# A change to a kernel

A Trainium2 kernel in raw Bass for eight cores. Each change is traced through the code before it is run; then its result is given, and at the end why.

## The inputs

From the reference program:

~~~python
kernel_name = 'mk_sandwich_d1_jaxref_2048_fb4429'
def setup_inputs(seed: int = 0):
    np.random.seed(seed)
    _w = jnp.asarray
    def _L0_attn_setup():
        import jax, jax.numpy as jnp
        import numpy as np
        DIM = 2048
        HEADS = 32
        WINDOW = 8
        B = 4
        N = 197
        def _local_mask(w, n):
            i = jnp.arange(n)[:, None]
            j = jnp.arange(n)[None, :]
            d = jnp.abs(i - j).astype(jnp.float32)
            in_win = (j >= i - w) & (j < i + w)
            return jnp.where(in_win, (w - d / 2.0) / w, 0.0)
        key = jax.random.key(seed)
        k1, k2, k3, k4 = jax.random.split(key, 4)
        x = jax.random.normal(k1, (B, N, DIM), dtype=jnp.float32)
        qkv_w = jax.random.normal(k2, (3 * DIM, DIM), dtype=jnp.float32) * 0.02
        proj_w = jax.random.normal(k3, (DIM, DIM), dtype=jnp.float32) * 0.02
        proj_b = jax.random.normal(k4, (DIM,), dtype=jnp.float32) * 0.02
        return {'x': x, 'qkv_w': qkv_w, 'proj_w': proj_w, 'proj_b': proj_b}
    _L0_attn_in = _L0_attn_setup()
    def _L0_ffn_setup():
        import jax, jax.numpy as jnp
        import numpy as np
        D_IN = 2048
        D_OUT = 2048
        EPS = 1e-05
        key = jax.random.key(seed)
        k_x, k_w = jax.random.split(key)
        x = jax.random.normal(k_x, (8, 2048, D_IN), dtype=jnp.float32)
        weight = jax.random.normal(k_w, (D_OUT, D_IN), dtype=jnp.float32)
        gamma = jnp.ones((D_OUT,), dtype=jnp.float32)
        beta = jnp.zeros((D_OUT,), dtype=jnp.float32)
        ln_weight = jnp.ones((D_IN,), dtype=jnp.float32)
        ln_bias = jnp.zeros((D_IN,), dtype=jnp.float32)
        return {'x': x, 'weight': weight, 'gamma': gamma, 'beta': beta, 'ln_weight': ln_weight, 'ln_bias': ln_bias}
    _L0_ffn_in = _L0_ffn_setup()
    _d = {
        "L0_attn_x": _L0_attn_in["x"],
        "L0_attn_qkv_w": _L0_attn_in["qkv_w"],
        "L0_attn_proj_w": _L0_attn_in["proj_w"],
        "L0_attn_proj_b": _L0_attn_in["proj_b"],
        "L0_ffn_weight": _L0_ffn_in["weight"],
        "L0_ffn_gamma": _L0_ffn_in["gamma"],
        "L0_ffn_beta": _L0_ffn_in["beta"],
        "L0_ffn_ln_weight": _L0_ffn_in["ln_weight"],
        "L0_ffn_ln_bias": _L0_ffn_in["ln_bias"],
    }
    _x0 = _d["L0_attn_x"]
    _d["L0_attn_x"] = jax.random.normal(jax.random.fold_in(jax.random.key(seed), 1), (1, 8192, 2048), dtype=_x0.dtype)
    del _x0
    return _d
~~~

## The kernel

This version passes the check below. Parts that the changes do not touch are left out, as marked.

~~~python
import numpy as np
import ml_dtypes
import concourse.bass as bass
import concourse.mybir as mybir
# ... lines 5 to 10 stand in the diff
D = 2048
HD = 64
NCORES = 8
OWN = 1024
HALO = 8
NT = 8
TOK = 1152
KWIN = 144
TOKQ = 1056
SW = NT * 2 * KWIN
NEG = -1.0e30
EPS = 1e-5
SEQ = 8192
NB = 512
HALFW = 8 * NB
FULLW = 16 * NB
class Count:
    def __init__(self, nc, name):
        self.sem = nc.alloc_semaphore(name)
        self.n = 0
    def on(self, inst):
        self.n += 1
        inst.then_inc(self.sem, 1)
        return self.n
def build_program():
    nc = bass.Bass("TRN2", target_bir_lowering=False)
    x_hbm = nc.dram_tensor("x_shard", [OWN + 2 * HALO, D], F32, kind="ExternalInput").ap()
# ... lines 38 to 40 left out
    ffn_wt = nc.dram_tensor("ffn_wt", [D, D], F32, kind="ExternalInput").ap()
    bias_bc = nc.dram_tensor("bias_bc", [3, 128, D], F32, kind="ExternalInput").ap()
    lnwb_bc = nc.dram_tensor("lnwb_bc", [2, 128, D], BF16, kind="ExternalInput").ap()
    masks = nc.dram_tensor("masks", [2, 128, SW], BF16, kind="ExternalInput").ap()
    ident_in = nc.dram_tensor("ident", [128, 128], BF16, kind="ExternalInput").ap()
    y_hbm = nc.dram_tensor("y_scratch", [OWN, D], F32, kind="Internal").ap()
    sc_scr = nc.dram_tensor("sc_scr", [1], F32, kind="Internal").ap()
    out_hbm = nc.dram_tensor("out", [OWN, D], F32, kind="ExternalOutput").ap()
    def sem(name):
        return nc.alloc_semaphore(name)
    def wblock(w, ng, hh):
        return w.rearrange("(k pp) o -> pp k o", pp=128)[:, hh * 8:(hh + 1) * 8, ng * NB:(ng + 1) * NB]
    ident = nc.alloc_sbuf_tensor("identb", [128, 128], BF16)
    stats = nc.alloc_sbuf_tensor("stats", [128, 80], F32)
    scalev = nc.alloc_sbuf_tensor("scalev", [128, 1], F32)
    nhalf = nc.alloc_sbuf_tensor("nhalf", [128, 1], F32)
    accD = nc.alloc_sbuf_tensor("accD", [128, 32], F32)
    def st(par, i):
        return stats[:, par * 8 + i:par * 8 + i + 1]
    ident_in_sem = sem("ident_in")
    zeroed = sem("zeroed")
    def vec_stats(v, own, pars, sums, sq_done, sq_base, var_ready):
        last = 0
        for par, source in zip(pars, sums):
            last = own.on(v.reduce_sum(st(par, 0), source, axis=AX.X))
        v.wait_ge(own.sem, last)
        for par in pars:
            last = own.on(v.tensor_scalar(st(par, 2), st(par, 0), 1.0 / D, None, ALU.mult))
        v.wait_ge(own.sem, last)
        for par in pars:
            own.on(v.tensor_mul(st(par, 3), st(par, 2), st(par, 2)))
        for i, par in enumerate(pars):
            v.wait_ge(sq_done, sq_base + i + 1)
            last = own.on(v.tensor_scalar(st(par, 4), st(par, 1), 1.0 / D, None, ALU.mult))
        v.wait_ge(own.sem, last)
        for par in pars:
            v.tensor_scalar(st(par, 4), st(par, 4), st(par, 3), EPS, ALU.subtract, ALU.add).then_inc(var_ready, 1)
    def act_rstd(s, own, pars, var_ready, var_base, rstd_ready):
        last = 0
        for i, par in enumerate(pars):
            s.wait_ge(var_ready, var_base + i + 1)
            last = own.on(s.activation(st(par, 3), st(par, 4), AF.Ln))
# ... lines 83 to 90 stand in the diff
                           nc.sbuf_tensor("VTOK", [128, 9 * D], BF16))
    QT, KT, VTOK = qt_cm.__enter__(), kt_cm.__enter__(), vt_cm.__enter__()
    with (
        nc.sbuf_tensor("xbuf", [128, 3 * D], F32) as xbuf,
        nc.sbuf_tensor("lnbf", [128, 3 * D], BF16) as lnbf,
        nc.sbuf_tensor("sqdump", [128, 3 * D], F32) as sqdump,
        nc.psum_tensor([128, 1024], BF16) as tpa0,
        nc.psum_tensor([128, 1024], BF16) as tpa1,
        nc.Block() as blk,
    ):
# ... lines 101 to 104 left out
        x_in = [sem(f"x_in{u}") for u in range(9)]
        halo_zero = sem("halo_zero")
        sq_done = sem("a_sq_done")
        var_ready = sem("a_var_ready")
        rstd_ready = sem("a_rstd_ready")
        applied = sem("a_applied")
        half_tr = sem("a_half_transposed")
        ev_v = sem("a_evacuated_v")
        ev_s = sem("a_evacuated_s")
        v_own = Count(nc, "a_v_own")
        s_own = Count(nc, "a_s_own")
# ... lines 116 to 121 left out
        def evac(u, half):
            src = tpa[half][:].rearrange("p (k c) -> p k c", c=128)
            return [(lnT3[:, half * 8:(half + 1) * 8, do:do + wd], src[:, :, so:so + wd]) for so, do, wd in pieces(u)]
        @blk.gpsimd
        def _(g):
            g.memset(lnT3[:, :, 1040:TOK], 0.0).then_inc(zeroed, 1)
            g.memset(nhalf[:], -0.5).then_inc(zeroed, 1)
            g.memset(xbuf[:, 0:D], 0.0).then_inc(halo_zero, 1)
        @blk.sync
        def _(q):
            q.dma_start(out=ident[:], in_=ident_in).then_inc(ident_in_sem, 16)
            q.wait_ge(halo_zero, 1)
            q.dma_start(out=xbuf[0:8, 0:D], in_=x_hbm[0:8, :]).then_inc(x_in[0], 16)
            q.dma_start(out=xbuf[64:72, 0:D], in_=x_hbm[OWN + HALO:OWN + 2 * HALO, :]).then_inc(x_in[0], 16)
            for u in range(1, 9):
                if prev_in_slot[u] is not None:
                    q.wait_ge(applied, prev_in_slot[u] + 1)
                    q.wait_ge(sq_done, prev_in_slot[u] + 1)
                q.dma_start(out=xs(u), in_=x_hbm[HALO + 128 * (u - 1):HALO + 128 * u, :]).then_inc(x_in[u], 16)
        @blk.scalar
        def _(s):
            s.wait_ge(zeroed, 2)
            s.wait_ge(halo_zero, 1)
            for us in groups:
                for u in us:
                    s.wait_ge(x_in[u], 32 if u == 0 else 16)
                    s.activation(sqdump[:, slot_of[u] * D:(slot_of[u] + 1) * D], xs(u), AF.Square,
                                 accum_out=st(slot_of[u], 1)).then_inc(sq_done, 1)
                act_rstd(s, s_own, [slot_of[u] for u in us], var_ready, us[0], rstd_ready)
                for u in us:
                    s.wait_ge(half_tr, 2 * u + 2)
                    for dst, src in evac(u, 1):
                        last = s.copy(dst, src)
                    last.then_inc(ev_s, 1)
        @blk.vector
        def _(v):
            v.wait_ge(zeroed, 2)
            v.wait_ge(halo_zero, 1)
            for us in groups:
                for u in us:
                    v.wait_ge(x_in[u], 32 if u == 0 else 16)
                vec_stats(v, v_own, [slot_of[u] for u in us], [xs(u) for u in us], sq_done, us[0], var_ready)
                for u in us:
                    if prev_in_slot[u] is not None:
                        v.wait_ge(half_tr, 2 * prev_in_slot[u] + 2)
# ... lines 167 to 174 left out
        def _(t):
            t.wait_ge(ident_in_sem, 16)
            for u in range(9):
                t.wait_ge(applied, u + 1)
                for half in range(2):
                    if u:
                        t.wait_ge(ev_v if half == 0 else ev_s, u)
                    for k8 in range(8):
                        kc = half * 8 + k8
                        last = t.transpose(tpa[half][:, k8 * 128:(k8 + 1) * 128],
                                           ls(u)[:, kc * 128:(kc + 1) * 128], ident[:])
                    last.then_inc(half_tr, 1)
    with (
        nc.sbuf_tensor("wstage", [128, 2 * D], F32) as wstage,
        nc.sbuf_tensor("wbf", [128, 2 * D], BF16) as wbf,
        nc.psum_tensor([128, 512], F32) as qk0,
        nc.psum_tensor([128, 512], F32) as qk1,
        nc.psum_tensor([128, 512], F32) as qk2,
        nc.psum_tensor([128, 512], F32) as qk3,
        nc.psum_tensor([128, 512], F32) as qk4,
        nc.psum_tensor([128, 512], F32) as qk5,
# ... lines 196 to 198 left out
        w_in = [sem("qk_w_in0"), sem("qk_w_in1")]
        cast = sem("qk_cast")
        strip_mm = sem("qk_strip_mm")
        ev_v = sem("qk_evacuated_v")
        ev_s = sem("qk_evacuated_s")
# ... lines 204 to 210 left out
        def _(q):
            for m in range(32):
                if m >= 2:
                    q.wait_ge(cast, m - 1)
                q.dma_start(out=wstage[:, (m % 2) * D:(m % 2 + 1) * D],
                            in_=qk_strips[m].rearrange("p k c -> p (k c)")).then_inc(w_in[m % 2], 16)
        @blk.vector
        def _(v):
            for m in range(32):
                par = m % 2
                v.wait_ge(w_in[par], 16 * (m // 2 + 1))
                if m >= 2:
                    v.wait_ge(strip_mm, m - 1)
                v.tensor_copy(wbf[:, par * D:(par + 1) * D], wstage[:, par * D:(par + 1) * D]).then_inc(cast, 1)
                v.wait_ge(strip_mm, m + 1)
                for dst, src in strip(m)[0::2]:
                    last = v.tensor_copy(dst, src)
                last.then_inc(ev_v, 1)
        @blk.scalar
        def _(s):
            for m in range(32):
                s.wait_ge(strip_mm, m + 1)
                dst, src = strip(m)[1]
                s.copy(dst, src).then_inc(ev_s, 1)
# ... lines 235 to 257 left out
        w_in = [sem("v_w_in0"), sem("v_w_in1")]
        cast = sem("v_cast")
        tile_mm = sem("v_tile_mm")
        ev_v = sem("v_evacuated_v")
        ev_s = sem("v_evacuated_s")
# ... lines 263 to 266 left out
        def _(q):
            for i in range(8):
                if i >= 2:
                    q.wait_ge(cast, i - 1)
                q.dma_start(out=vstage[:, (i % 2) * HALFW:(i % 2 + 1) * HALFW],
                            in_=wblock(v_w, i // 2, i % 2)).then_inc(w_in[i % 2], 16)
# ... lines 273 to 286 left out
        def _(s):
            for ng in range(4):
                for vt in range(1, 9, 2):
                    s.wait_ge(tile_mm, 9 * ng + vt + 1)
                    dst, src = vtile(9 * ng + vt)
                    s.copy(dst, src).then_inc(ev_s, 1)
# ... lines 293 to 308 left out
    with (
# ... lines 310 to 317 left out
        nc.psum_tensor([128, 512], F32) as sp3,
        nc.psum_tensor([128, 1024], BF16) as tpc0,
        nc.psum_tensor([128, 1024], BF16) as tpc1,
        nc.psum_tensor([128, 512], F32) as oc0,
        nc.psum_tensor([128, 512], F32) as oc1,
        nc.Block() as blk,
    ):
# ... lines 325 to 341 left out
        v_own = Count(nc, "att_v_own")
# ... lines 343 to 353 left out
        def _(t):
            for k in range(18):
                if k >= 2:
# ... lines 357 to 370 left out
                    for g4 in range(4):
# ... lines 372 to 384 left out
                        last.then_inc(o_mm, 1)
# ... lines 386 to 396 left out
        def _(v):
            v.wait_ge(mask_in, 32)
            for k in range(17):
                if k >= 1:
                    ph = k - 1
                    v.wait_ge(biased, 8 * ph + 8)
                    v.reduce_max(negmx(ph), tap3(ph), axis=AX.X, negate=True).then_inc(maxed, 1)
                    v.wait_ge(exped, ph + 1)
                    done = v_own.on(v.reduce_sum(negmx(ph), tap3(ph), axis=AX.X))
                    v.wait_ge(v_own.sem, done)
                    v.reciprocal(rccol(ph), negmx(ph)).then_inc(recip, 1)
                if k < 16:
# ... lines 409 to 411 left out
                    for i, (h2, b) in enumerate(units):
# ... lines 413 to 416 left out
        @blk.gpsimd
        def _(g):
# ... lines 419 to 439 left out
        @blk.scalar
        def _(s):
            for k in range(18):
                if k >= 2:
                    ph = k - 2
                    for g4 in range(4):
# ... lines 446 to 449 left out
                        s.copy(ptbuf[:, g4 * 1024:g4 * 1024 + 512], tbanks[g4 % 2][:, 0:512])
                        s.copy(ptbuf[0:16, g4 * 1024 + 512:g4 * 1024 + 1024],
                               tbanks[g4 % 2][0:16, 512:1024]).then_inc(p_ev, 1)
                    for ob in range(2):
                        s.wait_ge(o_mm, 4 * ph + 2 + ob + 1)
                        s.copy(lnT[:, ph * TOK + 8 + ob * 512:ph * TOK + 8 + ob * 512 + 512],
                               obanks[ob][:]).then_inc(o_ev, 1)
                if 1 <= k <= 16:
                    ph = k - 1
                    s.wait_ge(shifted, ph + 1)
                    s.activation(tap(ph), tap(ph), AF.Exp).then_inc(exped, 1)
# ... lines 461 to 499 stand in the diff
                if i >= 2:
# ... lines 501 to 811 stand in the diff
               L0_ffn_weight, L0_ffn_gamma, L0_ffn_beta, L0_ffn_ln_weight,
               L0_ffn_ln_bias):
    bf = ml_dtypes.bfloat16
    x = np.ascontiguousarray(np.asarray(L0_attn_x, dtype=np.float32)[0])
    qkv_w = np.asarray(L0_attn_qkv_w, dtype=np.float32)
    W2 = np.ascontiguousarray(qkv_w[:4096].T)
    qk_strips = np.ascontiguousarray(
        W2.reshape(16, 128, 32, 128).transpose(2, 1, 0, 3))
    v_w = np.ascontiguousarray(qkv_w[4096:].T)
    proj_wt = np.ascontiguousarray(np.asarray(L0_attn_proj_w, np.float32).T)
    ffn_wt = np.ascontiguousarray(np.asarray(L0_ffn_weight, np.float32).T)
    bias_bc = np.ascontiguousarray(np.stack([
# ... lines 824 to 827 left out
    lnwb_bc = np.ascontiguousarray(np.stack([
# ... lines 829 to 831 left out
    ident = np.eye(128, dtype=bf)
    xp = np.zeros((SEQ + 2 * HALO, D), np.float32)
    xp[HALO:HALO + SEQ] = x
    x_shards = [np.ascontiguousarray(xp[c * OWN: c * OWN + OWN + 2 * HALO])
# ... lines 836 to 853 left out
    shared = {
        "qk_strips": qk_strips, "v_w": v_w, "proj_wt": proj_wt,
        "ffn_wt": ffn_wt, "bias_bc": bias_bc, "lnwb_bc": lnwb_bc,
        "ident": ident,
# ... lines 858 to 873 left out
~~~

## The check

Each version is built for the chip and then run in the instruction-level simulator with its race detector on. The run must end, and the outputs must be finite and agree with the reference within bounds. A version can fail by a data race, a semaphore race, a deadlock, NaN or inf, wrong values, a read of memory that it has not written, or a refusal by the build. The simulator fills memory that was never written with NaN and refuses most reads of bytes that still belong to an earlier tile. The race detector takes semaphore waits and drains, with what follows from them, as order. Queue order serves between TensorE's matmuls and transposes, except in the row-tile case below; on another engine it does not order a compute instruction's write after an earlier compute instruction's read, whatever the distance. It also counts as data races, when nothing orders them, two engines on one PSUM bank and 32-partition quadrant, reads included; two matmuls from different row tiles of one tiling mode into one bank and quadrant; and two Pool instructions in which different Q7 cores both read or both write the same 16 partitions, the cores being counted from each operand's start partition. A wait on an engine's compute instruction covers its earlier compute instructions. Most reads of SBUF or PSUM bytes last written under another tensor's name are refused, padding included.

## Change 1, to the kernel above

~~~diff
--- before.py
+++ after.py
@@ -5,6 +5,7 @@
 from concourse.bass_utils import run_bass_kernel_spmd
 F32 = mybir.dt.float32
 BF16 = mybir.dt.bfloat16
+FP8 = mybir.dt.float8e4
 AF = mybir.ActivationFunctionType
 ALU = mybir.AluOpType
 AX = mybir.AxisListType
@@ -83,8 +84,7 @@
         s.wait_ge(own.sem, last)
         for par in pars:
             s.activation(st(par, 5), st(par, 3), AF.Exp, scale=nhalf[:]).then_inc(rstd_ready, 1)
-    big_lnT = nc.sbuf_tensor("lnT", [128, 16 * TOK], BF16)
-    lnT = big_lnT.__enter__()
+    lnT = nc.alloc_sbuf_tensor("lnT", [128, 16 * TOK], BF16)
     lnT3 = lnT[:].rearrange("p (k c) -> p k c", c=TOK)
     qt_cm, kt_cm, vt_cm = (nc.sbuf_tensor("QT", [128, 16 * TOKQ], BF16),
                            nc.sbuf_tensor("KT", [128, 16 * TOKQ], BF16),
@@ -461,39 +461,101 @@
     vt_cm.__exit__(None, None, None)
     kt_cm.__exit__(None, None, None)
     qt_cm.__exit__(None, None, None)
+    LEAD = 3
+    SLOTS = 1 + (NT - LEAD) + NT
+    FFN0 = 1 + NT - LEAD
+    NBANK = 6
+    HS = 1024
+    Wp = nc.alloc_sbuf_tensor("Wp", [128, 16 * D], BF16)
+    wp_at = nc.sbuf_base - 16 * D * 2
+    Wf = nc.alloc_sbuf_tensor("Wf", [128, 16 * D], FP8)
+    wf_at = nc.sbuf_base - 16 * D
+    pwstage = nc.alloc_sbuf_tensor_at("pwstage", [128, 2 * HALFW], F32, offset=wf_at)
+    gam = nc.alloc_sbuf_tensor_at("gam", [128, D], F32, offset=wp_at)
+    bet = nc.alloc_sbuf_tensor_at("bet", [128, D], F32, offset=wp_at + 4 * D)
+    fbuf = nc.alloc_sbuf_tensor_at("fbuf", [128, 3 * D], F32, offset=wp_at + 8 * D)
+    ybuf = nc.alloc_sbuf_tensor_at("ybuf", [128, 2 * D], F32, offset=wp_at + 20 * D)
     with (
-        nc.sbuf_tensor("x1", [128, NT * D], F32) as x1,
+        nc.sbuf_tensor("abuf", [128, 4 * D], F32) as abuf,
+        nc.sbuf_tensor("xre", [128, D], F32) as xre,
+        nc.sbuf_tensor("fwstage", [128, 2 * HS], F32) as fwstage,
+        nc.sbuf_tensor("xnb", [128, 2 * D], BF16) as xnb,
         nc.sbuf_tensor("projb", [128, D], F32) as projb,
-        nc.sbuf_tensor("pwstage", [128, 2 * HALFW], F32) as pwstage,
-        nc.sbuf_tensor("pwbf", [128, 2 * FULLW], BF16) as pwbf,
-        nc.sbuf_tensor("xre", [128, 2 * D], F32) as xre,
-        nc.sbuf_tensor("sqdump2", [128, 2 * D], F32) as sqdump2,
-        nc.psum_tensor([128, 512], F32) as dp0,
-        nc.psum_tensor([128, 512], F32) as dp1,
+        nc.sbuf_tensor("lnw", [128, D], BF16) as lnw,
+        nc.sbuf_tensor("lnb", [128, D], BF16) as lnb,
+        nc.sbuf_tensor("amaxc", [128, 32], F32) as amaxc,
+        nc.sbuf_tensor("tst", [128, NT * 16], F32) as tst,
+        nc.sbuf_tensor("srow", [1, 1], F32) as srow,
+        nc.psum_tensor([128, NBANK * NB], F32) as mbank,
+        nc.psum_tensor([128, 1024], BF16) as tpe0,
+        nc.psum_tensor([128, 1024], BF16) as tpe1,
         nc.Block() as blk,
     ):
-        dbanks = [dp0, dp1]
-        projb_in = sem("projb_in")
+        tpe = [tpe0, tpe1]
+        lead = [("p", t_, ng) for ng in range(4) for t_ in range(LEAD)]
+        rest = [("p", t_, ng) for t_ in range(LEAD, NT) for ng in range(4)]
+        ffn = [("f", t_, ng) for t_ in range(NT) for ng in range(4)]
+        gidx = {g: i for i, g in enumerate(lead + rest + ffn)}
+        vec_in = [sem(f"vec_in{i}") for i in range(3)]
+        gb_in = [sem("gam_in"), sem("bet_in")]
         w_in = [sem("p_w_in0"), sem("p_w_in1")]
         cast = sem("p_cast")
-        tile_mm = sem("p_tile_mm")
-        ev = sem("p_evac")
-        xre_in = [sem("xre_in0"), sem("xre_in1")]
-        sq_done = sem("p_sq_done")
-        var_ready = sem("p_var_ready")
-        rstd_ready = sem("p_rstd_ready")
-        x1_done = sem("x1_done")
-        y_out = sem("y_out")
-        v_own = Count(nc, "p_v_own")
-        s_own = Count(nc, "p_s_own")
-        @blk.gpsimd
-        def _(g):
-            g.dma_start(out=projb[:], in_=bias_bc[0]).then_inc(projb_in, 16)
-            for t_ in range(NT):
-                g.wait_ge(x1_done, t_ + 1)
-                g.dma_start(out=y_hbm[128 * t_:128 * t_ + 128, :],
-                            in_=x1[:, t_ * D:(t_ + 1) * D]).then_inc(y_out, 16)
-            g.wait_ge(y_out, 16 * NT)
+        fw_in = [sem("f_w_in0"), sem("f_w_in1")]
+        signed = sem("f_signed")
+        amaxed = sem("f_amaxed")
+        group_mm = sem("t_group_mm")
+        evacd = sem("t_evacd")
+        x_in = sem("t_x_in")
+        a_sq = sem("t_a_sq")
+        a_var = sem("t_a_var")
+        a_rstd = sem("t_a_rstd")
+        y_made = sem("t_y_made")
+        y_out = sem("t_y_out")
+        y_sq = sem("t_y_sq")
+        y_var = sem("t_y_var")
+        y_rstd = sem("t_y_rstd")
+        xn_made = sem("t_xn_made")
+        half_tr = sem("t_half_transposed")
+        tev_v = sem("t_tr_evac_v")
+        tev_s = sem("t_tr_evac_s")
+        col_max = sem("t_col_max")
+        all_max = sem("t_all_max")
+        max_out = sem("t_max_out")
+        max_in = sem("t_max_in")
+        y_in = [sem("t_y_in0"), sem("t_y_in1")]
+        f_made = sem("t_f_made")
+        f_sq = sem("t_f_sq")
+        f_var = sem("t_f_var")
+        f_rstd = sem("t_f_rstd")
+        f_bias = sem("t_f_bias")
+        f_normed = sem("t_f_normed")
+        out_made = sem("t_out_made")
+        out_done = [sem(f"t_out_done{i}") for i in range(3)]
+        v_own = Count(nc, "t_v_own")
+        s_own = Count(nc, "t_s_own")
+        def sc(t_, i, n=1):
+            return tst[:, t_ * 16 + i:t_ * 16 + i + n]
+        def at(t_):
+            return abuf[:, (t_ % 4) * D:(t_ % 4 + 1) * D]
+        def xb(t_):
+            return xnb[:, (t_ % 2) * D:(t_ % 2 + 1) * D]
+        def ft(t_):
+            return fbuf[:, (t_ % 3) * D:(t_ % 3 + 1) * D]
+        def yt(t_):
+            return ybuf[:, (t_ % 2) * D:(t_ % 2 + 1) * D]
+        def bank(i):
+            return mbank[:, (i % NBANK) * NB:(i % NBANK + 1) * NB]
+        def halfT(t_, half):
+            return (lnT3[:, half * 8:(half + 1) * 8, 8 + 128 * t_:8 + 128 * t_ + 128],
+                    tpe[half][:].rearrange("p (k c) -> p k c", c=128))
+        def fw_strip(i):
+            return ffn_wt[(i // 2) * 128:(i // 2 + 1) * 128, (i % 2) * HS:(i % 2 + 1) * HS]
+        def fw_slot(i):
+            return fwstage[:, (i % 2) * HS:(i % 2 + 1) * HS]
+        def strips(s):
+            return range(7 * (s - 1), min(32, 7 * s)) if s >= 1 else range(0)
+        def job(j):
+            return 0 <= j < NT
         @blk.sync
         def _(q):
             for i in range(8):
@@ -501,311 +563,240 @@
                     q.wait_ge(cast, i - 1)
                 q.dma_start(out=pwstage[:, (i % 2) * HALFW:(i % 2 + 1) * HALFW],
                             in_=wblock(proj_wt, i // 2, i % 2)).then_inc(w_in[i % 2], 16)
-            for t_ in range(NT):
-                if t_ >= 2:
-                    q.wait_ge(x1_done, t_ - 1)
-                q.dma_start(out=xre[:, (t_ % 2) * D:(t_ % 2 + 1) * D],
-                            in_=x_hbm[HALO + 128 * t_:HALO + 128 * t_ + 128, :]).then_inc(xre_in[t_ % 2], 16)
-        @blk.tensor
-        def _(t):
-            for ng in range(4):
-                par = ng % 2
-                t.wait_ge(cast, 2 * ng + 2)
-                for t_ in range(NT):
-                    n = NT * ng + t_
-                    if n >= 2:
-                        t.wait_ge(ev, n - 1)
-                    for kc in range(16):
-                        last = t.matmul(dbanks[t_ % 2][:],
-                                        lnT[:, kc * TOK + 8 + 128 * t_:kc * TOK + 8 + 128 * t_ + 128],
-                                        pwbf[:, par * FULLW + kc * NB:par * FULLW + (kc + 1) * NB],
-                                        start=(kc == 0), stop=(kc == 15))
-                    last.then_inc(tile_mm, 1)
-        @blk.vector
-        def _(v):
-            v.wait_ge(projb_in, 16)
-            for ng in range(4):
-                if ng >= 2:
-                    v.wait_ge(tile_mm, NT * (ng - 1))
-                for hh in range(2):
-                    v.wait_ge(w_in[hh], 16 * (ng + 1))
-                    v.tensor_copy(pwbf[:, (ng % 2) * FULLW + hh * HALFW:(ng % 2) * FULLW + (hh + 1) * HALFW],
-                                  pwstage[:, hh * HALFW:(hh + 1) * HALFW]).then_inc(cast, 1)
-                for t_ in range(NT):
-                    v.wait_ge(tile_mm, NT * ng + t_ + 1)
-                    v.scalar_tensor_tensor(x1[:, t_ * D + ng * NB:t_ * D + (ng + 1) * NB],
-                                           dbanks[t_ % 2][:], 1.0, projb[:, ng * NB:(ng + 1) * NB],
-                                           ALU.mult, ALU.add,
-                                           accum_out=accD[:, t_ * 4 + ng:t_ * 4 + ng + 1]).then_inc(ev, 1)
-            v.wait_ge(ev, 4 * NT)
-            for t0 in range(0, NT, 2):
-                vec_stats(v, v_own, [0, 1], [accD[:, t_ * 4:t_ * 4 + 4] for t_ in (t0, t0 + 1)],
-                          sq_done, t0, var_ready)
-                for t_ in (t0, t0 + 1):
-                    par = t_ % 2
-                    xa = x1[:, t_ * D:(t_ + 1) * D]
-                    v.wait_ge(rstd_ready, t_ + 1)
-                    v_own.on(v.tensor_mul(st(par, 6), st(par, 2), st(par, 5)))
-                    v.wait_ge(xre_in[par], 16 * (t_ // 2 + 1))
-                    done = v_own.on(v.scalar_tensor_tensor(xa, xa, st(par, 5), xre[:, par * D:(par + 1) * D],
-                                                           ALU.mult, ALU.add))
-                    v.wait_ge(v_own.sem, done)
-                    v.tensor_scalar(xa, xa, st(par, 6), None, ALU.subtract).then_inc(x1_done, 1)
-        @blk.scalar
-        def _(s):
-            s.wait_ge(ev, 4 * NT)
-            for t0 in range(0, NT, 2):
-                for t_ in (t0, t0 + 1):
-                    s.activation(sqdump2[:, (t_ % 2) * D:(t_ % 2 + 1) * D], x1[:, t_ * D:(t_ + 1) * D], AF.Square,
-                                 accum_out=st(t_ % 2, 1)).then_inc(sq_done, 1)
-                act_rstd(s, s_own, [0, 1], var_ready, t0, rstd_ready)
-    big_lnT.__exit__(None, None, None)
-    with (
-        nc.sbuf_tensor("ybuf", [128, 2 * D], F32) as ybuf,
-        nc.sbuf_tensor("scr_e", [128, 2 * D], F32) as scr_e,
-        nc.sbuf_tensor("lnbf2", [128, 2 * D], BF16) as lnbf2,
-        nc.sbuf_tensor("xnT", [128, 16 * 1024], BF16) as xnT,
-        nc.sbuf_tensor("ffnstage", [128, NT * D], BF16) as ffnstage,
-        nc.sbuf_tensor("fwstage", [128, 2 * HALFW], F32) as fwstage,
-        nc.sbuf_tensor("fwbf", [128, 2 * FULLW], BF16) as fwbf,
-        nc.sbuf_tensor("gam", [128, D], F32) as gam,
-        nc.sbuf_tensor("bet", [128, D], F32) as bet,
-        nc.sbuf_tensor("lnw", [128, D], BF16) as lnw,
-        nc.sbuf_tensor("lnb", [128, D], BF16) as lnb,
-        nc.sbuf_tensor("amaxc", [128, 16], F32) as amaxc,
-        nc.sbuf_tensor("srow", [1, 1], F32) as srow,
-        nc.psum_tensor([128, 1024], BF16) as tpe0,
-        nc.psum_tensor([128, 1024], BF16) as tpe1,
-        nc.psum_tensor([128, 512], F32) as ep0,
-        nc.psum_tensor([128, 512], F32) as ep1,
-        nc.Block() as blk,
-    ):
-        tpe = [tpe0, tpe1]
-        ebanks = [ep0, ep1]
-        vec_in = [sem(f"vec_in{i}") for i in range(4)]
-        w_in = [sem("f_w_in0"), sem("f_w_in1")]
-        signed = sem("f_signed")
-        amaxed = sem("f_amaxed")
-        y_in = [sem("y_in0"), sem("y_in1")]
-        sq_done = sem("f_sq_done")
-        var_ready = sem("f_var_ready")
-        rstd_ready = sem("f_rstd_ready")
-        ln2_done = sem("f_ln2_done")
-        ln3_done = sem("f_ln3_done")
-        lnw_done = sem("f_lnw_done")
-        aff_done = sem("f_aff_done")
-        half_tr = sem("f_half_transposed")
-        ev_v = sem("f_evacuated_v")
-        ev_s = sem("f_evacuated_s")
-        tile_mm = sem("f_tile_mm")
-        out_v = sem("f_out_v")
-        out_s = sem("f_out_s")
-        col_max = sem("f_col_max")
-        all_max = sem("f_all_max")
-        max_out = sem("f_max_out")
-        max_in = sem("f_max_in")
-        gam_done = sem("f_gam_done")
-        bet_done = sem("f_bet_done")
-        f_done = sem("f_done")
-        out_dma = [sem("out_dma0"), sem("out_dma1")]
-        v_own = Count(nc, "f_v_own")
-        s_own = Count(nc, "f_s_own")
-        def yb(t_):
-            return ybuf[:, (t_ % 2) * D:(t_ % 2 + 1) * D]
-        def sc(t_):
-            return scr_e[:, (t_ % 2) * D:(t_ % 2 + 1) * D]
-        def lb(t_):
-            return lnbf2[:, (t_ % 2) * D:(t_ % 2 + 1) * D]
-        def halfT(t_, half):
-            return (xnT[:].rearrange("p (k c) -> p k c", c=1024)[:, half * 8:(half + 1) * 8, 128 * t_:128 * t_ + 128],
-                    tpe[half][:].rearrange("p (k c) -> p k c", c=128))
-        def ffn_tile(n):
-            ng, t_ = divmod(n, NT)
-            return ffnstage[:, t_ * D + ng * NB:t_ * D + (ng + 1) * NB], ebanks[t_ % 2][:]
-        @blk.sync
-        def _(q):
-            def weights(ng):
-                for hh in range(2):
-                    if ng:
-                        q.wait_ge(signed, 2 * (ng - 1) + hh + 1)
-                        q.wait_ge(amaxed, 2 * (ng - 1) + hh + 1)
-                    q.dma_start(out=fwstage[:, hh * HALFW:(hh + 1) * HALFW],
-                                in_=wblock(ffn_wt, ng, hh)).then_inc(w_in[hh], 16)
-            weights(0)
-            for t_ in range(NT):
-                if t_ >= 2:
-                    q.wait_ge(ln2_done, t_ - 1)
-                q.dma_start(out=yb(t_), in_=y_hbm[128 * t_:128 * t_ + 128, :]).then_inc(y_in[t_ % 2], 16)
-            for ng in range(1, 4):
-                weights(ng)
+            for i in range(32):
+                if i >= 2:
+                    q.wait_ge(signed, i - 1)
+                    q.wait_ge(amaxed, i - 1)
+                q.dma_start(out=fw_slot(i), in_=fw_strip(i)).then_inc(fw_in[i % 2], 16)
             q.wait_ge(all_max, 1)
             q.dma_start(out=sc_scr[None, :], in_=srow[:]).then_inc(max_out, 16)
             q.wait_ge(max_out, 16)
             q.dma_start(out=scalev[:], in_=sc_scr[None, :].to_broadcast((128, 1))).then_inc(max_in, 16)
-            q.wait_ge(ln2_done, NT)
+            q.wait_ge(group_mm, gidx[("p", NT - 1, 3)] + 1)
+            q.dma_start(out=gam[:], in_=bias_bc[1]).then_inc(gb_in[0], 16)
+            q.dma_start(out=bet[:], in_=bias_bc[2]).then_inc(gb_in[1], 16)
             for t_ in range(NT):
+                q.wait_ge(y_out, 16 * (t_ + 1))
                 if t_ >= 2:
-                    q.wait_ge(f_done, t_ - 1)
-                q.dma_start(out=yb(t_), in_=y_hbm[128 * t_:128 * t_ + 128, :]).then_inc(y_in[t_ % 2], 16)
+                    q.wait_ge(out_made, t_ - 1)
+                q.dma_start(out=yt(t_), in_=y_hbm[128 * t_:128 * t_ + 128, :]).then_inc(y_in[t_ % 2], 16)
         @blk.gpsimd
         def _(g):
-            for i, (dst, src) in enumerate(((gam, bias_bc[1]), (bet, bias_bc[2]), (lnw, lnwb_bc[0]), (lnb, lnwb_bc[1]))):
+            for i, (dst, src) in enumerate(((projb, bias_bc[0]), (lnw, lnwb_bc[0]), (lnb, lnwb_bc[1]))):
                 g.dma_start(out=dst[:], in_=src).then_inc(vec_in[i], 16)
-            g.wait_ge(vec_in[2], 16)
-            for t_ in range(NT):
-                g.wait_ge(ln3_done, t_ + 1)
-                g.tensor_mul(sc(t_), sc(t_), lnw[:]).then_inc(lnw_done, 1)
-            g.wait_ge(col_max, 1)
-            g.tensor_reduce(srow[0:1, :], stats[:, 7:8], axis=AX.C, op=ALU.max).then_inc(all_max, 1)
-            g.wait_ge(vec_in[1], 16)
-            for t0 in range(0, NT, 2):
-                for t_ in (t0, t0 + 1):
-                    g.wait_ge(gam_done, t_ + 1)
-                    g.tensor_add(sc(t_), sc(t_), bet[:]).then_inc(bet_done, 1)
-                for t_ in (t0, t0 + 1):
-                    g.wait_ge(f_done, t_ + 1)
-                    g.dma_start(out=out_hbm[128 * t_:128 * t_ + 128, :], in_=sc(t_)).then_inc(out_dma[t_ % 2], 16)
-            g.wait_ge(out_dma[0], 16 * (NT // 2))
-            g.wait_ge(out_dma[1], 16 * (NT // 2))
+            g.dma_start(out=xre[:], in_=x_hbm[HALO:HALO + 128, :]).then_inc(x_in, 16)
+            for s_ in range(1, SLOTS + 1):
+                if s_ == FFN0:
+                    g.wait_ge(col_max, 1)
+                    g.tensor_reduce(srow[0:1, :], stats[:, 7:8], axis=AX.C, op=ALU.max).then_inc(all_max, 1)
+                j = s_ - 1
+                if job(j):
+                    g.wait_ge(y_made, j + 1)
+                    if j:
+                        g.wait_ge(y_out, 16 * j)
+                    g.dma_start(out=y_hbm[128 * j:128 * j + 128, :], in_=at(j)).then_inc(y_out, 16)
+                    if j + 1 < NT:
+                        g.dma_start(out=xre[:], in_=x_hbm[HALO + 128 * (j + 1):HALO + 128 * (j + 2), :]).then_inc(x_in, 16)
+                u = s_ - FFN0 - 1
+                if job(u):
+                    g.wait_ge(out_made, u + 1)
+                    g.dma_start(out=out_hbm[128 * u:128 * u + 128, :], in_=ft(u)).then_inc(out_done[u % 3], 16)
+            for i in range(3):
+                g.wait_ge(out_done[i], 16 * len(range(i, NT, 3)))
         @blk.tensor
         def _(t):
-            def ffn(ng, t_):
-                n = NT * ng + t_
-                if n >= 2:
-                    t.wait_ge(out_v if t_ % 2 == 0 else out_s, n // 2)
+            def group(stage, t_, ng):
+                i = gidx[(stage, t_, ng)]
+                if i >= NBANK:
+                    t.wait_ge(evacd, i - NBANK + 1)
+                w = Wp if stage == "p" else Wf
                 for kc in range(16):
-                    last = t.matmul(ebanks[t_ % 2][:],
-                                    xnT[:, kc * 1024 + 128 * t_:kc * 1024 + 128 * t_ + 128],
-                                    fwbf[:, (ng % 2) * FULLW + kc * NB:(ng % 2) * FULLW + (kc + 1) * NB],
+                    rhs = (w[:, (ng * 16 + kc) * NB:(ng * 16 + kc + 1) * NB] if stage == "p"
+                           else w[:, kc * D + ng * NB:kc * D + (ng + 1) * NB])
+                    last = t.matmul(bank(i), lnT[:, kc * TOK + 8 + 128 * t_:kc * TOK + 8 + 128 * t_ + 128], rhs,
                                     start=(kc == 0), stop=(kc == 15))
-                last.then_inc(tile_mm, 1)
-            for t0 in range(0, NT, 2):
-                for t_ in (t0, t0 + 1):
-                    t.wait_ge(aff_done, t_ + 1)
-                    for half in range(2):
-                        if t_:
-                            t.wait_ge(ev_v if half == 0 else ev_s, t_)
-                        for k8 in range(8):
-                            kc = half * 8 + k8
-                            last = t.transpose(tpe[half][:, k8 * 128:(k8 + 1) * 128],
-                                               lb(t_)[:, kc * 128:(kc + 1) * 128], ident[:])
-                        last.then_inc(half_tr, 1)
-                t.wait_ge(signed, 2)
-                t.wait_ge(ev_v, t0 + 2)
-                t.wait_ge(ev_s, t0 + 2)
-                ffn(0, t0)
-                ffn(0, t0 + 1)
-            for ng in range(1, 4):
-                t.wait_ge(signed, 2 * ng + 2)
-                for t_ in range(NT):
-                    ffn(ng, t_)
+                last.then_inc(group_mm, 1)
+            for ng in range(4):
+                t.wait_ge(cast, 2 * ng + 2)
+                for t_ in range(LEAD):
+                    group("p", t_, ng)
+            for s_ in range(1, SLOTS):
+                stage, t_ = ("p", s_ - 1 + LEAD) if s_ < FFN0 else ("f", s_ - FFN0)
+                if s_ == FFN0:
+                    t.wait_ge(signed, 32)
+                if stage == "f":
+                    t.wait_ge(tev_v, t_ + 1)
+                    t.wait_ge(tev_s, t_ + 1)
+                for ng in range(4):
+                    group(stage, t_, ng)
+                    j = s_ - 2
+                    if ng == 2 and job(j):
+                        t.wait_ge(xn_made, j + 1)
+                        for half in range(2):
+                            if j:
+                                t.wait_ge(tev_v if half == 0 else tev_s, j)
+                            for k8 in range(8):
+                                kc = half * 8 + k8
+                                last = t.transpose(tpe[half][:, k8 * 128:(k8 + 1) * 128],
+                                                   xb(j)[:, kc * 128:(kc + 1) * 128], ident[:])
+                            last.then_inc(half_tr, 1)
         @blk.scalar
         def _(s):
-            def sign(ng):
-                if ng >= 2:
-                    s.wait_ge(tile_mm, NT * (ng - 1))
-                for hh in range(2):
-                    s.wait_ge(w_in[hh], 16 * (ng + 1))
-                    s.activation(fwbf[:, (ng % 2) * FULLW + hh * HALFW:(ng % 2) * FULLW + (hh + 1) * HALFW],
-                                 fwstage[:, hh * HALFW:(hh + 1) * HALFW], AF.Sign).then_inc(signed, 1)
-            def keep(ng, t_):
-                s.wait_ge(tile_mm, NT * ng + t_ + 1)
-                dst, src = ffn_tile(NT * ng + t_)
-                s.copy(dst, src).then_inc(out_s, 1)
-            sign(0)
-            for t0 in range(0, NT, 2):
-                for t_ in (t0, t0 + 1):
-                    s.wait_ge(y_in[t_ % 2], 16 * (t_ // 2 + 1))
-                    if t_ >= 2:
-                        s.wait_ge(half_tr, 2 * (t_ - 2) + 2)
-                    s.activation(lb(t_), yb(t_), AF.Square, accum_out=st(t_ % 2, 1)).then_inc(sq_done, 1)
-                act_rstd(s, s_own, [0, 1], var_ready, 2 * t0, rstd_ready)
-                for t_ in (t0, t0 + 1):
-                    s.wait_ge(ln2_done, t_ + 1)
-                    s.activation(lb(t_), sc(t_), AF.Square, accum_out=st(t_ % 2, 1)).then_inc(sq_done, 1)
-                act_rstd(s, s_own, [0, 1], var_ready, 2 * t0 + 2, rstd_ready)
-                for t_ in (t0, t0 + 1):
-                    s.wait_ge(half_tr, 2 * t_ + 2)
-                    dst, src = halfT(t_, 1)
-                    s.copy(dst, src).then_inc(ev_s, 1)
-                keep(0, t0 + 1)
-            for ng in range(1, 4):
-                sign(ng)
-                for t_ in range(1, NT, 2):
-                    keep(ng, t_)
-            for t0 in range(0, NT, 2):
-                for t_ in (t0, t0 + 1):
-                    s.wait_ge(bet_done, t_ + 1)
-                    s.activation(lb(t_), sc(t_), AF.Square, accum_out=st(t_ % 2, 1)).then_inc(sq_done, 1)
-                act_rstd(s, s_own, [0, 1], var_ready, 2 * NT + t0, rstd_ready)
+            for i in range(8):
+                s.wait_ge(w_in[i % 2], 16 * (i // 2 + 1))
+                s.copy(Wp[:, i * HALFW:(i + 1) * HALFW],
+                       pwstage[:, (i % 2) * HALFW:(i % 2 + 1) * HALFW]).then_inc(cast, 1)
+            s.wait_ge(cast, 8)
+            for s_ in range(1, SLOTS + 1):
+                todo = list(strips(s_))
+                def sign(n):
+                    for _ in range(min(n, len(todo))):
+                        i = todo.pop(0)
+                        s.wait_ge(fw_in[i % 2], 16 * (i // 2 + 1))
+                        s.activation(Wf[:, i * HS:(i + 1) * HS], fw_slot(i), AF.Sign, saturate=False).then_inc(signed, 1)
+                j, u = s_ - 1, s_ - FFN0 - 1
+                if job(j):
+                    s.wait_ge(evacd, gidx[("p", j, 3)] + 1)
+                    if j >= 2:
+                        s.wait_ge(half_tr, 2 * (j - 2) + 2)
+                    s.activation(xb(j), at(j), AF.Square, accum_out=sc(j, 4)).then_inc(a_sq, 1)
+                sign(2)
+                if job(u):
+                    s.wait_ge(f_made, u + 1)
+                    if job(j):
+                        s.wait_ge(a_sq, j + 1)
+                    elif u == 2:
+                        s.wait_ge(half_tr, 2 * NT - 2)
+                    elif u == 3:
+                        s.wait_ge(half_tr, 2 * NT)
+                    else:
+                        s.wait_ge(f_sq, u - 1)
+                    s.activation(xb(u), ft(u), AF.Square, accum_out=sc(u, 14)).then_inc(f_sq, 1)
+                if job(j):
+                    s.wait_ge(a_var, j + 1)
+                    done = s_own.on(s.activation(sc(j, 7), sc(j, 6), AF.Ln, bias=EPS))
+                    s.wait_ge(s_own.sem, done)
+                    s.activation(sc(j, 7), sc(j, 7), AF.Exp, scale=-0.5).then_inc(a_rstd, 1)
+                if job(u):
+                    s.wait_ge(f_var, u + 1)
+                    done = s_own.on(s.activation(sc(u, 14), sc(u, 14), AF.Ln, bias=EPS))
+                    s.wait_ge(s_own.sem, done)
+                    s.activation(sc(u, 14), sc(u, 14), AF.Exp, scale=-0.5).then_inc(f_rstd, 1)
+                sign(2)
+                if job(u):
+                    s.wait_ge(f_bias, u + 1)
+                    s.activation(ft(u), ft(u), AF.Identity, bias=sc(u, 15), scale=sc(u, 14)).then_inc(f_normed, 1)
+                if job(s_ - 2):
+                    s.wait_ge(half_tr, 2 * (s_ - 2) + 2)
+                    dst, src = halfT(s_ - 2, 1)
+                    s.copy(dst, src).then_inc(tev_s, 1)
+                if job(j):
+                    s.wait_ge(y_made, j + 1)
+                    s.wait_ge(a_sq, j + 1)
+                    if job(u):
+                        s.wait_ge(f_sq, u + 1)
+                    s.activation(xb(j), at(j), AF.Square, accum_out=sc(j, 10)).then_inc(y_sq, 1)
+                    s.wait_ge(y_var, j + 1)
+                    done = s_own.on(s.activation(sc(j, 12), sc(j, 12), AF.Ln, scale=1.0 + EPS, bias=EPS * EPS))
+                    s.wait_ge(s_own.sem, done)
+                    s.activation(sc(j, 12), sc(j, 12), AF.Exp, scale=-0.5).then_inc(y_rstd, 1)
+                sign(3)
         @blk.vector
         def _(v):
-            def amax(ng):
-                for hh in range(2):
-                    v.wait_ge(w_in[hh], 16 * (ng + 1))
-                    v.reduce_max(amaxc[:, 2 * ng + hh:2 * ng + hh + 1], fwstage[:, hh * HALFW:(hh + 1) * HALFW],
-                                 axis=AX.X, apply_absolute_value=True).then_inc(amaxed, 1)
-            def keep(ng, t_):
-                v.wait_ge(tile_mm, NT * ng + t_ + 1)
-                dst, src = ffn_tile(NT * ng + t_)
-                v.tensor_copy(dst, src).then_inc(out_v, 1)
-            amax(0)
-            for t0 in range(0, NT, 2):
-                ts = (t0, t0 + 1)
-                for t_ in ts:
-                    v.wait_ge(y_in[t_ % 2], 16 * (t_ // 2 + 1))
-                vec_stats(v, v_own, [0, 1], [yb(t_) for t_ in ts], sq_done, 2 * t0, var_ready)
-                for t_ in ts:
-                    v.wait_ge(rstd_ready, 2 * t0 + t_ % 2 + 1)
-                    if t_ >= 2:
-                        v.wait_ge(lnw_done, t_ - 1)
-                    v.tensor_scalar(sc(t_), yb(t_), st(t_ % 2, 2), st(t_ % 2, 5),
-                                    ALU.subtract, ALU.mult).then_inc(ln2_done, 1)
-                v.wait_ge(ln2_done, t0 + 2)
-                vec_stats(v, v_own, [0, 1], [sc(t_) for t_ in ts], sq_done, 2 * t0 + 2, var_ready)
-                for t_ in ts:
-                    v.wait_ge(rstd_ready, 2 * t0 + 2 + t_ % 2 + 1)
-                    v.tensor_scalar(sc(t_), sc(t_), st(t_ % 2, 2), st(t_ % 2, 5),
-                                    ALU.subtract, ALU.mult).then_inc(ln3_done, 1)
-                v.wait_ge(vec_in[3], 16)
-                for t_ in ts:
-                    v.wait_ge(lnw_done, t_ + 1)
-                    v.tensor_add(lb(t_), sc(t_), lnb[:]).then_inc(aff_done, 1)
-                for t_ in ts:
-                    v.wait_ge(half_tr, 2 * t_ + 1)
-                    dst, src = halfT(t_, 0)
-                    v.tensor_copy(dst, src).then_inc(ev_v, 1)
-                keep(0, t0)
-            for ng in range(1, 4):
-                amax(ng)
-                if ng == 3:
-                    v.wait_ge(amaxed, 8)
-                    v.reduce_max(stats[:, 7:8], amaxc[:, 0:8], axis=AX.X).then_inc(col_max, 1)
+            def then(inst):
+                v.wait_ge(v_own.sem, v_own.on(inst))
+            def evac(t_, ng):
+                v.wait_ge(group_mm, gidx[("p", t_, ng)] + 1)
+                v.scalar_tensor_tensor(at(t_)[:, ng * NB:(ng + 1) * NB], bank(gidx[("p", t_, ng)]), 1.0,
+                                       projb[:, ng * NB:(ng + 1) * NB], ALU.mult, ALU.add,
+                                       accum_out=sc(t_, ng)).then_inc(evacd, 1)
+            def evac_ffn(t_, ng):
+                if ng == 0 and t_ >= 3:
+                    v.wait_ge(out_done[t_ % 3], 16 * (t_ // 3))
+                v.wait_ge(group_mm, gidx[("f", t_, ng)] + 1)
+                v.tensor_mul(ft(t_)[:, ng * NB:(ng + 1) * NB], bank(gidx[("f", t_, ng)]),
+                             gam[:, ng * NB:(ng + 1) * NB]).then_inc(evacd, 1)
+            def stats_of(total, squares, mean, var, sq_sem, n, var_sem):
+                then(v.tensor_scalar(mean, total, 1.0 / D, None, ALU.mult))
+                then(v.tensor_mul(total, mean, mean))
+                v.wait_ge(sq_sem, n)
+                v.tensor_scalar(var, squares, 1.0 / D, total, ALU.mult, ALU.subtract).then_inc(var_sem, 1)
+            for ng in range(4):
+                if ng == 0:
+                    v.wait_ge(vec_in[0], 16)
+                for t_ in range(LEAD):
+                    evac(t_, ng)
+            v.wait_ge(vec_in[1], 16)
+            v.wait_ge(vec_in[2], 16)
+            for s_ in range(1, SLOTS + 1):
+                j, c, u, p = s_ - 1, s_ - 2, s_ - FFN0, s_ - FFN0 - 1
+                todo = list(strips(s_))
+                def amax(n):
+                    for _ in range(min(n, len(todo))):
+                        i = todo.pop(0)
+                        v.wait_ge(fw_in[i % 2], 16 * (i // 2 + 1))
+                        v.reduce_max(amaxc[:, i:i + 1], fw_slot(i), axis=AX.X,
+                                     apply_absolute_value=True).then_inc(amaxed, 1)
+                def take(ng):
+                    if s_ < FFN0:
+                        evac(s_ - 1 + LEAD, ng)
+                    elif s_ < SLOTS:
+                        evac_ffn(u, ng)
+                if s_ == FFN0:
+                    v.wait_ge(amaxed, 32)
+                    v.reduce_max(stats[:, 7:8], amaxc[:, 0:32], axis=AX.X).then_inc(col_max, 1)
+                if job(c):
+                    v.wait_ge(y_out, 16 * (c + 1))
+                    v.wait_ge(y_sq, c + 1)
+                    then(v.scalar_tensor_tensor(at(c), at(c), sc(c, 11), lnw[:], ALU.subtract, ALU.mult))
+                    v.wait_ge(y_rstd, c + 1)
+                    if c >= 2:
+                        v.wait_ge(half_tr, 2 * (c - 2) + 2)
+                    v.scalar_tensor_tensor(xb(c), at(c), sc(c, 12), lnb[:], ALU.mult, ALU.add).then_inc(xn_made, 1)
+                if s_ == FFN0:
                     v.wait_ge(max_in, 16)
-                    v.wait_ge(vec_in[0], 16)
-                    gs = v_own.on(v.tensor_scalar(gam[:], gam[:], scalev[:], None, ALU.mult))
-                for t_ in range(0, NT, 2):
-                    keep(ng, t_)
-            v.wait_ge(v_own.sem, gs)
-            v.wait_ge(out_v, 4 * NT // 2)
-            v.wait_ge(out_s, 4 * NT // 2)
-            for t0 in range(0, NT, 2):
-                ts = (t0, t0 + 1)
-                for t_ in ts:
-                    if t_ >= 2:
-                        v.wait_ge(out_dma[t_ % 2], 16 * (t_ // 2))
-                    v.tensor_mul(sc(t_), ffnstage[:, t_ * D:(t_ + 1) * D], gam[:]).then_inc(gam_done, 1)
-                for t_ in ts:
-                    v.wait_ge(bet_done, t_ + 1)
-                vec_stats(v, v_own, [0, 1], [sc(t_) for t_ in ts], sq_done, 2 * NT + t0, var_ready)
-                for t_ in ts:
-                    par = t_ % 2
-                    v.wait_ge(rstd_ready, 2 * NT + t_ + 1)
-                    v_own.on(v.tensor_mul(st(par, 6), st(par, 2), st(par, 5)))
-                    v.wait_ge(y_in[par], 16 * (NT // 2 + t_ // 2 + 1))
-                    done = v_own.on(v.scalar_tensor_tensor(sc(t_), sc(t_), st(par, 5), yb(t_), ALU.mult, ALU.add))
-                    v.wait_ge(v_own.sem, done)
-                    v.tensor_scalar(sc(t_), sc(t_), st(par, 6), None, ALU.subtract).then_inc(f_done, 1)
+                    v.wait_ge(gb_in[0], 16)
+                    then(v.tensor_scalar(gam[:], gam[:], scalev[:], None, ALU.mult))
+                    v.wait_ge(gb_in[1], 16)
+                if job(j):
+                    v.wait_ge(evacd, gidx[("p", j, 3)] + 1)
+                    then(v.reduce_sum(sc(j, 9), sc(j, 0, 4), axis=AX.X))
+                    stats_of(sc(j, 9), sc(j, 4), sc(j, 5), sc(j, 6), a_sq, j + 1, a_var)
+                amax(2)
+                take(0)
+                if job(p):
+                    stats_of(sc(p, 13), sc(p, 14), sc(p, 15), sc(p, 14), f_sq, p + 1, f_var)
+                if job(j):
+                    v.wait_ge(a_rstd, j + 1)
+                    v.tensor_mul(sc(j, 8), sc(j, 5), sc(j, 7))
+                    v.wait_ge(x_in, 16 * (j + 1))
+                    v.wait_ge(a_sq, j + 1)
+                    v.scalar_tensor_tensor(at(j), at(j), sc(j, 7), xre[:], ALU.mult, ALU.add,
+                                           accum_out=sc(j, 9)).then_inc(y_made, 1)
+                if job(p):
+                    v.wait_ge(f_rstd, p + 1)
+                    then(v.tensor_mul(sc(p, 15), sc(p, 15), sc(p, 14)))
+                    v.tensor_scalar(sc(p, 15), sc(p, 15), sc(p, 8), -1.0, ALU.add, ALU.mult).then_inc(f_bias, 1)
+                take(1)
+                amax(2)
+                take(2)
+                if job(c):
+                    v.wait_ge(half_tr, 2 * c + 1)
+                    dst, src = halfT(c, 0)
+                    v.tensor_copy(dst, src).then_inc(tev_v, 1)
+                if job(j):
+                    v.wait_ge(y_made, j + 1)
+                    stats_of(sc(j, 9), sc(j, 10), sc(j, 11), sc(j, 12), y_sq, j + 1, y_var)
+                if job(p):
+                    v.wait_ge(y_in[p % 2], 16 * (p // 2 + 1))
+                    v.wait_ge(f_normed, p + 1)
+                    v.tensor_add(ft(p), ft(p), yt(p)).then_inc(out_made, 1)
+                amax(3)
+                take(3)
+                if job(u):
+                    v.wait_ge(evacd, gidx[("f", u, 3)] + 1)
+                    v.scalar_tensor_tensor(ft(u), ft(u), 1.0, bet[:], ALU.mult, ALU.add,
+                                           accum_out=sc(u, 13)).then_inc(f_made, 1)
     return nc
 _NC_CACHE = {}
 def _host_prep(L0_attn_x, L0_attn_qkv_w, L0_attn_proj_w, L0_attn_proj_b,
~~~

### Trace

1. Hunks in the diff's order.
 - `FP8` is added.
 - `lnT` becomes a permanent allocation.
 - After the Q/K/V exits come `Wp`, `Wf`, and five overlays placed by offset: `pwstage`, `gam`/`bet`, `fbuf`, `ybuf`.
 - The two final blocks merge into one, with `abuf`, `xre`, `fwstage`, `xnb`, small tiles, a six-bank `mbank` and `tpe0/1`.
 - New semaphores and helpers follow.
 - The queues are rewritten: sync streams 8 + 32 weight pieces, scalar casts and signs, vector evacuates by slot, gpsimd stores, tensor runs 12 + 20 + 32 groups.

2. Space in bytes per partition. `lnT` 36864, `Wp` 65536, `Wf` 32768, `abuf` 32768. `xre`, `fwstage`, `xnb`, `projb` take 8192 each (32768). `lnw` + `lnb` 8192, for 208896 so far. `amaxc` 128, `tst` 512, `srow` 4, `ident` 256, `stats` 320, `scalev` and `nhalf` 8, `accD` 128 bring it to 210252. The Trainium skill's SBUF page leaves about 208 KiB, 212992. About 2.7 KB remain for padding, so it fits as printed. PSUM: 6 + 1 + 1 = 8 banks.

3. Overlays. `pwstage` is 2*4096*4 = 32768, exactly `Wf`. In `Wp`, `gam` sits at 0..8192, `bet` to 16384, `fbuf` to 40960, `ybuf` to 57344, all under 65536. Can a sign overwrite `pwstage` too early? `s.wait_ge(cast, 8)` covers all eight copies. Can `gam` land while projection still reads `Wp`? Sync waits `group_mm` at gidx 31 + 1 = 32, the last projection group. `ybuf` follows on that queue, and `fbuf` is written only after an FFN `group_mm`, 33 or more. Each overlay is fully written under its own name before it is read.

4. Weight layout. Piece i of `Wp` starts at i*4096 = (ng*16 + hh*8)*512, matching `(ng * 16 + kc) * NB`. Strip i holds rows of kc = i//2 and column half i%2, at i*1024 = kc*2048 + half*1024, matching `kc * D + ng * NB`. Signs -1, 0, 1 are exact in fp8. The moving operand is fp8 with bf16 stationary; the Trainium skill does not say that the two dtypes must agree, and no printed line objects.

5. Banks. Group i waits `evacd >= i - 5`, the evacuation of i-6. Vector order: lead with ng outer and t inner, then t 3..7 in slots 1..5, then FFN 0..7 in slots 6..13. That is exactly `gidx` order. Group 6 waits 1; group 32 waits 27; group 63 waits 58. Different groups in flight hold different banks.

6. `abuf` reuse. In slot 2, `evac(4)` writes the bytes of tile 0. Is the vector read of `at(0)` for `xb(0)` ordered before it? Between them `then(v.reduce_sum(...))` for j=1 waits on a later vector instruction, which covers earlier ones. Slots 3, 4, 5 have the same with j = 2, 3, 4. The store is covered by `y_out >= 16*(c+1)` and scalar's read by `y_sq >= c+1`.

7. `xnb` serves both as dump and data. Slot 7: Square of j=6 waits `half_tr >= 10`; u=0 on the same half waits `a_sq >= 7`; the second Square waits `f_sq >= 1`. Slot 9: u=2 waits `half_tr >= 14`, tile 6. Slot 10: u=3 waits 16, tile 7. From u=4, `f_sq >= u-1` covers the dump two back. The vector write for c waits `y_sq` and `half_tr` of c-2. Closed.

8. `lnT` columns. Tile 0 is rewritten in slot 2, after lead groups of tile 0; tile 3 (projected in slot 1) in slot 5; tile 7 (slot 5) in slot 9. The chain through `y_made`, `xn_made` and `half_tr` orders the writes. FFN tile t waits `tev_v` and `tev_s` at t+1; for t=7, slot 13, both came in slot 9.

9. Strips and progress. Slots 1..5 take 7, 7, 7, 7, 4 = 32. Sync strip i waits `signed` and `amaxed` at i-1, so strip 6 needs 5 signs. Vector's last three in slot 1 come after it issued `y_var`, so scalar reaches `sign(3)`. In slot 6 vector issues `col_max` first, gpsimd has only loads and y stores 0..4 before it, and sync returns `max_in`; `gb_in[0]` needs group 31, whose slot 5 is finished. No cycle.

10. Slot 7 across engines. Scalar gives `a_sq`, then `f_sq`; vector gives `a_var`, then `f_var`; scalar both rstds; vector `y_made`, `f_bias`; scalar then waits `half_tr >= 12`, produced after tensor's ng=2, whose bank needs only `evacd >= 33`. Scalar then gives `y_sq`, which vector awaits after its half copy. Progress holds. Slot 14 finishes u=7.

11. DMA semaphores. `y_out` has one store in flight through `g.wait_ge(y_out, 16 * j)`. `x_in` is reissued after `y_made`, which consumed both count and buffer. `y_in`, `fw_in` and `w_in` alternate, with the consumer awaited. `out_done[t%3]` is awaited before `fbuf` reuse: t=3 at 16, t=6 at 32.

12. Arithmetic. `y` lacks the subtraction of mean*rstd, held in `sc(j,8)`. The next norm ignores a constant shift, and the final bias is -(mean_f*rstd_f + sc8), restoring it. The double norm gives var*(1+eps)+eps², as the Ln's scale and bias write. `gam` is scaled once, before any FFN evacuation.

13. Small columns. `sc(j,9)` is overwritten by mean² and later by the accumulator; `a_rstd` closes the gap. In-place `sc(u,14)` runs through `f_sq`, `f_var`, `f_rstd`. Scalar's Identity over `ft(u)` after its own Square read is ordered by `f_bias`, which follows `f_sq`. Vector's `sc(j,8)` is read six slots later, after many own waits.

14. Operands. The new immediates `bias=EPS` and `bias=EPS * EPS` are on activations; the Trainium skill's ScalarE page allows an immediate scale and bias. Each vector op has at most one PSUM input, and gpsimd stays off PSUM.

15. Forecast: no fault is found. The riskiest access is the `abuf` slot reuse by `evac(4)`, closed by the own-semaphore wait after `reduce_sum` with `y_out` and `y_sq`. Residual risk lies with the builder's view of the float biases, the fp8/bf16 pair and the tight space.

Verdict before the run: it passes the check (chance of passing: 75 in 100).

### Result

The version failed with a data race.

~~~text
RaceCondition: Single-core race (core 0)
READ(tst) without proper synchronization with prior op WRITE(tst) which is DVE instruction #676, but this READ is only synchronized with DVE instructions through #675.
Prior Instruction I-8147 : DVE TensorScalarPtr out=[dt.float32@fbuf_5952_set:[[6144, 128], [1, 2048]], dt.float32@tst_set+61:[[128, 128], [1, 1]]] in=[dt.float32@fbuf_5952_set:[[6144, 128], [1, 2048]], 1, dt.float32@bet_5951_set:[[2048, 128], [1, 2048]]] op0=AluOpType.mult reverse0=False op1=AluOpType.add reverse1=False apply_transpose=False is_tensor_scalar_addr=False is_scalar_tensor_tensor=True is_tensor_tensor_scan=False negate_second_output=False  update:S[t_f_made]++1
Current Instruction I-8151 : DVE TensorScalarPtr out=[dt.float32@tst_set+63:[[128, 128], [1, 1]]] in=[dt.float32@tst_set+61:[[128, 128], [1, 1]], 0.00048828125] op0=AluOpType.mult reverse0=False op1=AluOpType.bypass reverse1=False apply_transpose=False is_tensor_scalar_addr=False is_scalar_tensor_tensor=False is_tensor_tensor_scan=False negate_second_output=False  update:S[t_v_own]++1
~~~

## Trying a fix

The prior instruction I-8147, DVE #676, is the `f_made` operation: its accumulator output writes `tst` column 61 = 3*16 + 13, that is `sc(3, 13)`. The current instruction I-8151 is the first one of `stats_of`, which reads column 61 into column 63. Vector is ordered only through #675, by the `evacd` wait before `f_made`. Tile 3 ends slot 9 and is read in slot 10. For p = 0 to 2, in slots 7 to 9, a `then` under `job(c)` or `job(j)` happens to wait between the two. In slot 10 c = 8 and j = 9, so both blocks are skipped and queue order alone remains. The change's line `stats_of(sc(p, 13), ...)` set it off; p = 4 to 7 have the same gap. A repair needs a wait that covers the `f_made` operation, or an explicit drain, before that read; a wait on `f_made` in this place serves every p. The other printed Vector column reads follow a counted wait.

~~~diff
--- before.py
+++ after.py
@@ -766,4 +766,5 @@
                 take(0)
                 if job(p):
+                    v.wait_ge(f_made, p + 1)
                     stats_of(sc(p, 13), sc(p, 14), sc(p, 15), sc(p, 14), f_sq, p + 1, f_var)
                 if job(j):
~~~

`f_made` reaches p + 1 only when the accumulator of tile p is written, so columns 13 of tiles 3 to 7 are ordered before their reads. The producer stands earlier in Vector's own queue, in the previous slot, so the wait cannot deadlock; no count or space changes. Slots 10 to 14 were hidden by this stop, but their `f_sq`, `f_rstd`, `f_normed` and `out_done` waits close on a recount. Wrong values at the end remain the main risk. Chance of passing: 88 in 100.

The patched version passed the check.

The run confirms the cause and the whole patch, one wait with no second hunk; the patched version was not run on a chip. It cures the fault and keeps the change whole. All that it gives up is that Vector may not begin `stats_of` for p before the `f_made` operation is complete. For p = 0 to 2 the wait repeats order already there. The printed code shows no other place to mend.

## Why change 1 failed

The rule that decides is that queue order on VectorE does not order a read after an earlier write. The Trainium skill's VectorE page agrees: the DRAIN does not make a same-engine read-after-write safe. Before the change, `v.wait_ge(ev, 4 * NT)` stood between the `accD` accumulators and their sum, and the FFN sums came from `reduce_sum` in `vec_stats`, followed by `v.wait_ge(own.sem, last)`. For tile 7 no Vector operation lies between in slot 14, so a stale sum on a chip is likely (not run).

The trace in hindsight. Step 13 fell short. It treated the small columns, yet followed only `sc(j,9)`, `sc(u,14)` and `sc(j,8)`; the hand-over of `sc(u, 13)` was never visited. Step 10 took slot 7 as the sample, where `job(j)` still supplies own-semaphore waits, and it reached slot 14 only with "Slot 14 finishes u=7", for progress and not for ordering. Step 15's "no fault is found" rests on that gap, and the access it calls riskiest, the `abuf` reuse, is not the one that failed.

Following slot 10 in the code would have shown it: `strips(10)` is empty as well, and `take(0)` waits on tensor and DMA only. In the failing version `f_made` is awaited by scalar alone, whereas the matching `y_made` has `v.wait_ge(y_made, j + 1)` on vector before its `stats_of`. The patched version gives `f_made` the same form.

The space sum of step 2, the bank counts of step 5, the strip counts of step 9 and the `xnb` waits of step 7 recount correctly.

To carry over. In a software-pipelined loop with conditional jobs, check each hand-over from a compute engine to itself, TensorE apart and `accum_out` columns included, in the drain slots where other jobs' waits have dropped out; an increment that only another engine awaits does not by itself order the writer's own engine.
